# A change to a kernel

A Trainium2 kernel in raw Bass. Each change is traced through the code before it is run; then its result is given, and at the end why.

## The inputs

From the reference program:

~~~python
kernel_name = 'mk_conv_preact_d4_conv_nchw512_r2_907f02'
~~~

The reference program's inputs, by name, type and shape:

~~~text
x: float32 [16, 256, 32, 32]
L0_conv_w: float32 [256, 256]
L0_conv_bias: float32 [256]
L1_conv_w_v: float32 [32, 32, 8]
L1_conv_w1: float32 [16, 32, 8]
L1_conv_gn_gamma: float32 [128]
L1_conv_gn_beta: float32 [128]
L1_conv_w2: float32 [18, 16]
L1_conv_b2: float32 [18]
L2_conv_dw_w: float32 [256, 1, 3, 3]
L2_conv_dw_b: float32 [256]
L2_conv_bn1_g: float32 [256]
L2_conv_bn1_b: float32 [256]
L2_conv_bn1_m: float32 [256]
L2_conv_bn1_v: float32 [256]
L2_conv_pw_w: float32 [256, 256, 1, 1]
L2_conv_pw_b: float32 [256]
L2_conv_bn2_g: float32 [256]
L2_conv_bn2_b: float32 [256]
L2_conv_bn2_m: float32 [256]
L2_conv_bn2_v: float32 [256]
L3_conv_dw_w: float32 [256, 1, 3, 3]
L3_conv_dw_b: float32 [256]
L3_conv_ln_g: float32 [256]
L3_conv_ln_b: float32 [256]
L3_conv_off_w: float32 [256, 288]
L3_conv_off_b: float32 [288]
L3_conv_mask_w: float32 [256, 144]
L3_conv_mask_b: float32 [144]
L3_conv_in_w: float32 [256, 256]
L3_conv_in_b: float32 [256]
L3_conv_out_w: float32 [256, 256]
L3_conv_out_b: float32 [256]
~~~

## The kernel

This version passes the check below. Parts that the changes do not touch are left out, as marked.

~~~python
from contextlib import ExitStack
from itertools import count
import concourse.bass as bass
import numpy as np
from concourse import mybir
F32 = mybir.dt.float32
I32 = mybir.dt.int32
ALU = mybir.AluOpType
ACT = mybir.ActivationFunctionType
AX = mybir.AxisListType
P = 128
B, C, H, W = 16, 256, 32, 32
K = C // P
N = H * W
HALF = N // 2
HR = H // 2
TILES = N // P
TR = P // W
GN_EPS, LN_EPS, BN_EPS = 1e-5, 1e-5, 1e-5
DW_THRESH, PW_THRESH = 4.0, 0.001
TAPS = 9
G = 16
CG = C // G
OM = G * 3 * TAPS
TG = TILES * G
REACH = 3
E = 2 * REACH + 1
R = REACH + 1
D = 2 * R + 1
PADW = W + 2 * R
PADH = H + 2 * R
PIXELS = PADH * PADW
JB = 4
BW = W // JB
SLOTS = BW + 2 * R
HG = JB * G
QROWS = H // 4
Q = QROWS * W
SPAN = D * BW
XROW = D * BW * SLOTS * HG
PAIR = C + CG
FOUND = P
RING = 3
SAVED = 3
POINTS = TAPS * TG
TOP = 16
UNSET = 1000
FAR = 4096
LEAD = 3
END = 1 << 30
STEP = {"gn0": -LEAD, "L0": 3}
for _name, _after, _steps in (("L1", "L0", 16), ("dyn", "L1", 9), ("L2", "dyn", 11), ("pw", "L2", 9), ("L3", "pw", 4),
                              ("ln", "L3", 11), ("om", "ln", 5), ("sparse", "om", 8), ("end", "sparse", 4)):
    STEP[_name] = STEP[_after] + _steps
UNITS = 2 * D
BUILD_AT = [STEP["gn0"] + 2.3] + [STEP["L0"] + i for i in (1, 2, 4, 6, 8, 11)] + [STEP["L1"] + 4.5, STEP["dyn"] + 0.2] \
    + [STEP["L2"] + 3.5, STEP["pw"] + 1, STEP["pw"] + 2, STEP["L3"] + 3.5, STEP["ln"], STEP["ln"] + 2, STEP["ln"] + 3,
       STEP["om"] - 0.1, STEP["om"] + 4]
SECOND_HATS_AT = STEP["dyn"] + 1
FIRST_BAND_AT = STEP["om"] + 6
SAMPLE_AT = [STEP["L1"] + 1.1, STEP["L2"] + 2, STEP["L3"] + 2, STEP["om"] + 5]
RESULT_AT = [STEP["dyn"] + 1.1, STEP["pw"], STEP["ln"] - 1, STEP["end"]]
POINTERS_AT, PLACES_AT, VALUES_AT, TURNED_AT, MIXED_AT = (STEP["L0"] + i for i in (1.5, 4.5, 8.5, 9.5, 11.5))
def weave(*streams):
    at = [next(stream, END) for stream in streams]
    while min(at) < END:
        i = at.index(min(at))
        at[i] = next(streams[i], END)
COLS = {}
_at = 0
for _name, _n in (("q_bias", K), ("dw2_b", K), ("bn1_g", K), ("bn1_b", K), ("bn1_m", K), ("bn1_v", K),
                  ("pw_b", K), ("bn2_g", K), ("bn2_b", K), ("bn2_m", K), ("bn2_v", K), ("dw3_b", K),
                  ("ln_g", K), ("ln_b", K), ("out_b", K), ("t_gamma", 1), ("t_beta", 1),
                  ("dw2", K * TAPS), ("dw3", K * TAPS), ("b2", K * TAPS)):
    COLS[_name] = (_at, _n)
    _at += _n
NCOLS = _at
WTS = {}
_at = 0
for _name, _n in (("w0", C), ("wv", C), ("w1", P), ("pw", C), ("in_w", C), ("om_w", OM), ("out_w", C)):
    WTS[_name] = (_at, _n)
    _at += _n
NWTS = _at
CST = {}
_at = 0
for _name, _n in (("ident", P), ("group8", P), ("mean256", P), ("code", TG), ("tap_code", TAPS), ("earlier", P), ("pixel_code", Q), ("place", TOP), ("ones", TOP), ("group_code", G), ("floor_scale", 5), ("table_at", 3),
                  ("row_at", 2), ("step_scale", 2), ("step_shift", 2), ("partition", TOP), ("minus_e", E),
                  ("half", 2), ("eps", 1)):
    CST[_name] = (_at, _n)
    _at += _n
NCST = _at
def build(nc, x_in, weights_in, wout_in, w2x_in, cols_in, rows_in, consts_in, out, batches=B):
    ctx = ExitStack()
    with ctx:
        def sb(name, shape, dt=F32):
            return ctx.enter_context(nc.sbuf_tensor(name, shape, dt))
        def sem(name):
            return ctx.enter_context(nc.semaphore(name))
        def dram(name, shape):
            return nc.dram_tensor(name, shape, F32, kind="Internal").ap()
# ... lines 101 to 114 left out
        qx = sb("qx", [P, K * (H + 2) * (W + 2)])
        work = sb("work", [P, 4 * N])
        big = sb("big", [P, TILES, C])
        keys = sb("keys", [P, TAPS * TG])
        mout = sb("mout", [P, TAPS * TG])
# ... lines 120 to 122 left out
        spread = sb("spread", [P, 3, D, HG])
        partial = sb("partial", [P, 3 * E * HG + RING * D * HG])
        band = sb("band", [P, QROWS, SLOTS, HG])
        near = sb("near", [P, JB, C])
        samp = sb("samp", [P, 4, Q])
        mixed = sb("mixed", [P, 2, C])
        pixel = sb("pixel", [P, 2])
        onehot = sb("onehot", [P, Q])
        gat = sb("gat", [P, 2, PAIR])
        tops = sb("tops", [P, 2, TOP])
        res = sb("res", [P, K, Q])
        stats = sb("stats", [P, K, 2, 6])
        small = sb("small", [P, 64])
        rs = sb("rs", [P, 176])
        red = sb("red", [P, TG])
        table_idx = sb("table_idx", [P, 3], I32)
        row_idx = sb("row_idx", [P, 2], I32)
        fli = sb("fli", [P, 8], I32)
        zeros = sb("zeros", [P, P])
        tick = sb("tick", [1, 32])
        pdone = sb("pdone", [1, 1])
        runs = sb("runs", [P, 8])
        out_idx = sb("out_idx", [P, 3], I32)
        more_row = sb("more_row", [1, B])
        runs_i = sb("runs_i", [1, 2], I32)
        q = qx[:, 0:K * N].rearrange("p (k n) -> p k n", k=K)
        xvp = qx[:, :].rearrange("p (k h w) -> p k h w", k=K, h=H + 2)
        acc = work[:, 0:K * N].rearrange("p (k n) -> p k n", k=K)
        tr = work[:, K * N:K * N + N]
        e = tr[:, 0:K * C].rearrange("p (k n) -> p k n", k=K)
        et = tr[:, K * C:2 * K * C].rearrange("p (k n) -> p k n", k=K)
        pwm = tr[:, 0:K * C].rearrange("p (k n) -> p k n", k=K)
        tmp = work[:, 3 * N:4 * N].rearrange("p (b n) -> p b n", b=2)
        ranked = work[:, 0:TOP * FOUND].rearrange("p (j r) -> p j r", j=TOP)
        more = work[:, 0:N]
        more_at = work[:, N:2 * N]
        value = tmp[:, 0, 0:C]
        valueT = tmp[:, 0, C:2 * C].rearrange("p (k r) -> p k r", k=K)
        qT = big
        addend = partial[:, 0:3 * E * HG]
        ring = partial[:, 3 * E * HG:].rearrange("p (r n) -> p r n", r=RING)
        xflat = x[:, :, :].rearrange("p k n -> p (k n)")
        def cst_(name):
            a, n = CST[name]
            return cst[:, a:a + n]
        def col(name, i=0, n=1):
            return cols[:, COLS[name][0] + i:COLS[name][0] + i + n]
        def wt(name, k, a=0, n=None):
            s, m = WTS[name]
            return wts[:, k, s + a:s + a + (m if n is None else n)]
        ident = cst_("ident")
        ps = ctx.enter_context(nc.psum_tensor("ps", [P, 8, 512], F32))
        s_load = sem("s_weights_loaded")
        s_x = sem("s_x_loaded")
        s_zero = sem("s_border_zeroed")
        s_zeroed_dram = sem("s_dram_zeroed")
        s_vset = sem("s_vector_setup")
        s_gset = sem("s_pool_setup")
        s_v = sem("s_vector_chain")
        s_a = sem("s_scalar_hats")
        s_gstat = sem("s_channel_stats")
        s_gsum = sem("s_group_stats")
        s_var = sem("s_group_variance")
        s_rstd = sem("s_group_rstd")
        s_norm = sem("s_normed")
        s_q = sem("s_q_psum")
        s_qs = sem("s_q_sbuf")
        s_qt = sem("s_qT_psum")
        s_qta = sem("s_qT_sbuf")
        s_sc = sem("s_scores_psum")
        s_mx = sem("s_score_max")
        s_e = sem("s_exp_scores")
        s_et = sem("s_eT_psum")
        s_ets = sem("s_eT_sbuf")
        s_att = sem("s_attention_psum")
        s_x1 = sem("s_x_after_attention")
        s_t1 = sem("s_t_psum")
        s_tsc = sem("s_t_scale")
        s_tr = sem("s_t_relu")
        s_xv = sem("s_xv_psum")
        s_xvs = sem("s_xv_sbuf")
        s_xvz = sem("s_xv_border_zeroed")
        s_dw0 = sem("s_depthwise_first_tap")
        s_w = sem("s_kernel_psum")
        s_wu = sem("s_kernel_used")
        s_dw = sem("s_depthwise_done")
        s_h = sem("s_h_relu")
        s_pwm = sem("s_pruned_pointwise_weights")
        s_pw = sem("s_pointwise_psum")
        s_h2 = sem("s_h2_relu")
        s_xmid = sem("s_x_before_layer_3")
        s_xmidw = [sem(f"s_x_before_layer_3_in_dram_{i}") for i in range(SAVED)]
        s_flat = sem("s_normed_unbordered")
        s_xpr = sem("s_xproj_psum")
        s_xprs = sem("s_xproj_sbuf")
        s_imgw = [sem(f"s_img_in_dram_{i}") for i in range(SAVED)]
        s_dw3 = sem("s_depthwise3_done")
        s_mean = sem("s_ln_mean_psum")
        s_cent = sem("s_ln_centered")
        s_sq = sem("s_ln_squared")
        s_lvar = sem("s_ln_var_psum")
        s_sd = sem("s_ln_sd")
        s_xhat = sem("s_ln_normed")
        s_gelu = sem("s_gelu")
        s_om = sem("s_om_psum")
        s_oms = sem("s_om_sbuf")
        s_abs = sem("s_offsets_absolute")
        s_msub = sem("s_mask_minus_max")
        s_mexp = sem("s_mask_exp")
        s_keys = sem("s_far_point_keys")
        s_code = sem("s_point_codes")
        s_counted = sem("s_far_points_of_a_partition")
        s_total = sem("s_more_passes_counted")
        s_totals = sem("s_more_passes_psum")
        s_ask = sem("s_more_image_indices")
        s_keysin = sem("s_more_keys_loaded")
        s_row = sem("s_far_points_row_psum")
        s_runs = sem("s_more_passes")
        s_omd = sem("s_offsets_and_mask_in_dram")
        s_rv = sem("s_more_passes_chain")
        s_first = sem("s_first_pass_chain")
        s_cnt = [sem(f"s_points_taken_{i}") for i in range(2)]
# ... lines 245 to 276 left out
        N_LOAD = 6
        PHASE_LOADS = 16 * (QROWS + JB)
        ROWS_A_SLOT = UNITS // RING
        block = ctx.enter_context(nc.Block())
        def bank(b, n=512, at=0):
            return ps[:, b, at:at + n]
        def rows_of(t3, k, half):
            return t3[:, k, 1 + half * HR:1 + (half + 1) * HR, 1:1 + W]
        def shifted(t3, k, i, j, r0=0, nr=H):
            return t3[:, k, r0 + i:r0 + i + nr, j:j + W]
        def wait(eng, semaphore, value):
            if value > 0:
                eng.wait_ge(semaphore, value)
        def slot_of(n):
            return n % SAVED, n // SAVED + 1
        ticks = count()
        def wait_apart(eng, semaphore, value):
            eng.wait_ge(semaphore, value)
            if eng is nc.gpsimd:
                cell = next(ticks)
                eng.tensor_tensor(tick[:, cell:cell + 1], cst_("half")[0:1, 0:1], cst_("half")[0:1, 0:1], ALU.add)
        def run(side, taps, sample):
            for b in range(-1, batches + 1):
                streams = []
                if 0 <= b - 1:
                    streams.append(sample(b - 1))
                if 0 <= b < batches:
                    streams.append(taps(b))
                if b + 1 < batches:
                    streams.append(side(b + 1))
                weave(*streams)
        @block.sync
        def _(sp):
            def load_x(f):
                if f > 0:
                    slot, uses = slot_of(f - 1)
                    sp.wait_ge(s_xmidw[slot], uses * 16)
                sp.dma_start(x[:, :, :], x_in[bass.ds(f, 1)].rearrange("o (k p) n -> p (o k) n", p=P))\
                    .then_inc(s_x, 16)
# ... lines 316 to 338 left out
            def load_band(n, quarter):
                wait(sp, s_s, 4 * n + quarter)
                for yl in range(QROWS):
                    sp.dma_start(band[yl * BW:yl * BW + D * BW, yl, :, :].rearrange("p s h -> p (s h)"),
                                 taps_dram[n % 2, quarter * QROWS + yl]).then_inc(s_bl, 16)
                for j in range(JB):
                    sp.dma_start(near[:, j, :], img_dram[n, quarter * QROWS:quarter * QROWS + 2 * R + QROWS,
                                                         R + j * BW:R + (j + 1) * BW, :]).then_inc(s_bl, 16)
            def side(f):
                yield STEP["L3"] + 1
                slot, uses = slot_of(f)
                sp.wait_ge(s_xmid, f + 1)
                sp.dma_start(xmid_dram[slot], xflat).then_inc(s_xmidw[slot], 16)
                yield STEP["L3"] + 8
                if f == 0:
                    sp.wait_ge(s_zeroed_dram, 16 * fills)
                for t in range(TILES):
                    if t % 2 == 0:
                        yield STEP["L3"] + 8 + t // 2
                    sp.wait_ge(s_xprs, f * TILES + t + 1)
                    sp.dma_start(img_dram[f, R + t * TR:R + (t + 1) * TR, R:R + W, :], big[:, t, :])\
# ... lines 360 to 369 left out
            def taps(n):
                yield STEP["gn0"]
                wait(sp, s_bl, PHASE_LOADS * 4 * (n - 1))
                for u in range(UNITS):
                    yield BUILD_AT[u] + 0.5
# ... lines 375 to 392 left out
            def sample(n):
                slot, uses = slot_of(n)
                for quarter in range(4):
                    at = SAMPLE_AT[quarter]
                    yield at - 1
                    k = 4 * n + quarter
                    wait(sp, s_stored, 16 * k)
                    sp.wait_ge(s_xmidw[slot], uses * 16)
                    sp.dma_start(res[:, :, :], xmid_dram[slot].rearrange("p (k n) -> p k n", k=K)[:, :, quarter * Q:(quarter + 1) * Q])\
# ... lines 402 to 413 left out
        def _(pe):
            pe.wait_ge(s_load, 16 * N_LOAD)
            pe.wait_ge(s_zero, 6)
            def group_stats(stat, c):
                pe.wait_ge(s_gstat, stat)
                pe.matmul(bank(7, c), cst_("group8"), small[:, 0:c], start=True, stop=True).then_inc(s_gsum, 1)
            def product(b, w, t, signal):
                for k in range(K):
                    mm = pe.matmul(bank(b), w(k), t(k), start=(k == 0), stop=(k == K - 1))
                mm.then_inc(signal, 1)
            def half_of(t3, h):
                return lambda k: t3[:, k, h * HALF:(h + 1) * HALF]
            def side(f):
# ... lines 427 to 477 left out
                for i in range(K * TAPS * 2):
                    half, tap, h = i // (2 * TAPS), i // 2 % TAPS, i % 2
                    if i >= 4:
                        pe.wait_ge(s_wu, f * 2 * K * TAPS + i - 3)
                    pe.matmul(bank(4 + i % 4), w2x[:, half, tap, :], tr[:, h * HALF:(h + 1) * HALF],
                              start=True, stop=True).then_inc(s_w, 1)
# ... lines 484 to 523 left out
                yield STEP["sparse"] + 1
                wait(pe, s_res, 4 * (f - 2) + 3)
                first_ranks(0, f)
                pe.wait_ge(s_counted, f + 1)
                pe.matmul(ps[0:1, 2, 16:16 + P], runs[:, 0:1], ident, start=True, stop=True).then_inc(s_row, 1)
            def first_ranks(way, turn):
                pe.wait_ge(s_cnt[way], turn + 1)
                pe.matmul(bank(2, 1), cst_("earlier"), rs[:, 16:17], start=True, stop=True).then_inc(s_base[way], 1)
            def point_list(way, turn):
                pe.wait_ge(s_ranked[way], turn + 1)
                for j in range(TOP):
                    mm = pe.matmul(bank(2, 2, 8), ranked[:, j, :], tops[:, :, j], start=(j == 0), stop=(j == TOP - 1))
                mm.then_inc(s_list[way], 1)
            def turn_values(way, turn):
                pe.wait_ge(s_val[way], turn + 1)
                for k in range(K):
                    mm = pe.transpose(bank(3, FOUND, k * FOUND), value[:, k * P:(k + 1) * P], ident)
                mm.then_inc(s_vt[way], 1)
            def mix_values(way, turn):
                pe.wait_ge(s_vts[way], turn + 1)
                for k in range(K):
                    mm = pe.matmul(bank(2, C, 256), valueT[:, k, :], wt("out_w", k), start=(k == 0), stop=(k == K - 1))
                mm.then_inc(s_u[way], 1)
            def taps(n):
                yield STEP["gn0"] + 2.1
                point_list(0, n)
                yield TURNED_AT
                turn_values(0, n)
                yield MIXED_AT
                mix_values(0, n)
            def sample(n):
                for quarter in range(4):
                    yield SAMPLE_AT[quarter]
                    at = 4 * n + quarter
                    wait(pe, s_samp, at)
                    for b in range(2):
                        pe.matmul(bank(b), zeros[:, :], cst[:, 0:512], start=True, stop=False, skip_group_check=True)
                    pe.wait_ge(s_bl, PHASE_LOADS * (at + 1))
                    for gq in range(4):
                        for j in range(JB):
                            a, z = R if j == 0 else 0, SLOTS - R if j == JB - 1 else SLOTS
                            for s in range(4):
                                g = 4 * gq + s
# ... lines 567 to 573 left out
                    pe.wait_ge(s_oh, at + 1)
                    wait(pe, s_res, at - 1)
                    for half in range(2):
                        o = bank(2 + quarter % 2, Q, half * Q)
                        for gq in range(4):
                            pe.matmul(o, wout[:, gq, half * P:(half + 1) * P], samp[:, gq, :], start=(gq == 0), stop=False)
                        mm = pe.matmul(o, mixed[:, n % 2, half * P:(half + 1) * P], onehot[:, :], start=False, stop=True)
                    mm.then_inc(s_o, 1)
            run(side, taps, sample)
# ... lines 583 to 588 left out
            with pe.Fori(first, end) as it:
# ... lines 590 to 595 left out
                for k in range(K):
                    for h in range(2):
                        if k:
                            pe.wait_ge(s_new, it * 2 * K + h + 1)
                        pe.matmul(bank(2 + h), value[:, k * P:(k + 1) * P], more_at[:, h * HALF:(h + 1) * HALF],
                                  start=True, stop=True).then_inc(s_part, 1)
        @block.vector
        def _(ve):
# ... lines 604 to 630 left out
            ve.wait_ge(s_zero, 6)
            chain, weights_chain = [0], [0]
            def link(ins):
                chain[0] += 1
                ins.then_inc(s_v, 1)
                ve.wait_ge(s_v, chain[0])
            def build(ins):
                weights_chain[0] += 1
                ins.then_inc(s_wb, 1)
                return weights_chain[0]
            def side(f):
# ... lines 642 to 661 left out
                def group_norm(stat, start):
                    yield from moments(lambda k, h: x[:, k, h * HALF:(h + 1) * HALF], K, stat, start)
                def depthwise(dst, w, start, before):
                    ve.wait_ge(s_dw0, before + 2)
                    for tap in range(1, TAPS):
                        for k in range(K):
                            o = dst[:, k, :].rearrange("p (h w) -> p h w", h=H)
                            last = vec.scalar_tensor_tensor(out=o, in0=shifted(xp, k, tap // 3, tap % 3),
                                                            scalar=col(w, k * TAPS + tap), in1=o,
                                                            op0=ALU.mult, op1=ALU.add)
                            if tap == TAPS - 1:
                                last.then_inc(s_dw if w == "dw2" else s_dw3, 1)
                            else:
                                link(last)
                        if tap % 2 == 0:
                            yield start + tap // 2
                yield STEP["gn0"]
                ve.wait_ge(s_x, f * 16 + 16)
                yield from group_norm(f * 5 + 1, STEP["gn0"])
                yield STEP["L0"] + 10
                ve.wait_ge(s_sc, f + 1)
                vec.tensor_reduce(small[:, 32:34], bank(4).rearrange("p (m d) -> p m d", m=K), AX.X, ALU.max,
                                  negate=True).then_inc(s_mx, 1)
                yield STEP["L0"] + 12
                ve.wait_ge(s_e, f * 2 + 2)
                link(vec.reciprocal(small[:, 36:38], small[:, 34:36]))
                for j in range(4):
                    yield STEP["L0"] + 14 + j // 2
                    ve.wait_ge(s_att, f * 4 + j + 1)
                    o = x[:, j // 2, j % 2 * HALF:(j % 2 + 1) * HALF]
                    last = vec.scalar_tensor_tensor(out=o, in0=bank(4 + j), scalar=small[:, 36 + j // 2:37 + j // 2],
                                                    in1=o, op0=ALU.mult, op1=ALU.add)
                last.then_inc(s_x1, 1)
                ve.wait_ge(s_x1, f + 1)
                yield STEP["L1"]
                yield from group_norm(f * 5 + 2, STEP["L1"])
                yield STEP["L1"] + 5
                ve.wait_ge(s_t1, f * 2 + 2)
                yield from moments(lambda k, h: bank(4 + h), 1, f * 5 + 3, STEP["L1"] + 5)
                yield STEP["L1"] + 8
                ve.wait_ge(s_rstd, f * 9 + 5)
                link(vec.tensor_tensor(small[:, 40:41], col("t_gamma"), small[:, 28:29], ALU.mult))
                link(vec.tensor_tensor(small[:, 42:43], small[:, 12:13], small[:, 40:41], ALU.mult))
                vec.tensor_tensor(small[:, 41:42], col("t_beta"), small[:, 42:43], ALU.subtract).then_inc(s_tsc, 1)
                yield STEP["dyn"]
                ve.wait_ge(s_xvz, f + 1)
                ve.wait_ge(s_xvs, f * 4 + 4)
                summed = 0
                for i in range(K * TAPS * 2):
                    half, tap, h = i // (2 * TAPS), i // 2 % TAPS, i % 2
                    if i % 4 == 0:
                        yield STEP["dyn"] + i // 4 + 1
                    wait(ve, s_v, summed)
                    ve.wait_ge(s_w, f * 2 * K * TAPS + i + 1)
                    o = acc[:, half, h * HALF:(h + 1) * HALF]
                    t = o if tap == 0 else tmp[:, h, :]
                    vec.scalar_tensor_tensor(
                        out=t.rearrange("p (h w) -> p h w", w=W), in0=bank(4 + i % 4).rearrange("p (h w) -> p h w", w=W),
                        scalar=col("b2", half * TAPS + tap), in1=shifted(xvp, half, tap // 3, tap % 3, h * HR, HR),
                        op0=ALU.add, op1=ALU.mult).then_inc(s_wu, 1)
                    if h == 1 and tap > 0:
                        ve.wait_ge(s_wu, f * 2 * K * TAPS + i + 1)
                        o = acc[:, half, :]
                        chain[0] += 1
                        summed = chain[0]
                        vec.tensor_tensor(o, o, work[:, 3 * N:4 * N], ALU.add).then_inc(s_v, 1)
                yield STEP["dyn"] + 10
                ve.wait_ge(s_v, summed)
                link(vec.tensor_tensor(xflat, xflat, work[:, 0:K * N], ALU.add))
                yield STEP["L2"]
                yield from group_norm(f * 5 + 4, STEP["L2"])
                yield STEP["L2"] + 4
                yield from depthwise(acc, "dw2", STEP["L2"] + 4, f * 4)
                yield STEP["pw"] - 1
                ve.wait_ge(s_h, f * 2 + 2)
                for k in range(K):
                    last = vec.tensor_reduce(small[:, 44 + k:45 + k], q[:, k, :], AX.X, ALU.max)
                link(last)
                link(vec.tensor_scalar(small[:, 46:48], small[:, 44:46], DW_THRESH, None, ALU.is_ge))
                for k in range(K):
                    vec.tensor_scalar(pwm[:, k, :], wt("pw", k), small[:, 46 + k:47 + k], None, ALU.mult)\
                        .then_inc(s_pwm, 1)
                yield STEP["pw"] + 3
                ve.wait_ge(s_h2, f * 4 + 4)
                for k in range(K):
                    last = vec.tensor_reduce(small[:, 48 + k:49 + k], acc[:, k, :], AX.X, ALU.max)
                link(last)
                link(vec.tensor_scalar(small[:, 50:52], small[:, 48:50], PW_THRESH, None, ALU.is_ge))
                for k in range(K):
                    last = vec.scalar_tensor_tensor(out=x[:, k, :], in0=acc[:, k, :], scalar=small[:, 50 + k:51 + k],
                                                    in1=x[:, k, :], op0=ALU.mult, op1=ALU.add)
                last.then_inc(s_xmid, 1)
                ve.wait_ge(s_xmid, f + 1)
                yield STEP["L3"]
                yield from group_norm(f * 5 + 5, STEP["L3"])
                yield STEP["L3"] + 4
                yield from depthwise(q, "dw3", STEP["L3"] + 4, f * 4 + 2)
                for t in range(TILES):
                    if t % 4 == 0:
                        yield STEP["L3"] + 8 + t // 4
                    if t % 2 == 0:
                        ve.wait_ge(s_xpr, f * 4 + t // 2 + 1)
                    vec.tensor_tensor(big[:, t, :], bank(4 + t // 2, C, t % 2 * C), rows[:, 0:C], ALU.add)\
                        .then_inc(s_xprs, 1)
                yield STEP["ln"] + 1
                ve.wait_ge(s_mean, f * 2 + 2)
                for k in range(K):
                    for h in range(2):
                        o = q[:, k, h * HALF:(h + 1) * HALF]
                        last = vec.tensor_tensor(o, o, bank(4 + h), ALU.subtract)
                    last.then_inc(s_cent, 1)
                yield STEP["ln"] + 4
                ve.wait_ge(s_sd, f * 2 + 2)
                link(vec.reciprocal(tr, tr))
                for k in range(K):
                    vec.tensor_tensor(q[:, k, :], q[:, k, :], tr, ALU.mult).then_inc(s_xhat, 1)
                wait(ve, s_hx, 2 * f)
                wait(ve, s_hy, 2 * f)
                for t in range(TILES):
                    yield STEP["om"] + (t + 1) // 2
# ... lines 782 to 801 left out
                link(vec.tensor_tensor(qx[:, 0:POINTS], keys[:, :], mout[:, :], ALU.max))
                wait(ve, s_omd, f * 112)
                ve.wait_ge(s_code, f + 1)
                link(vec.scalar_tensor_tensor(out=keys[:, :], in0=qx[:, 0:POINTS], scalar=float(REACH), in1=qx[:, POINTS:2 * POINTS],
# ... lines 806 to 814 left out
            scaled, floored, larger = rs[:, 52:57], rs[:, 57:62], rs[:, 62:67]
            tap, cell, across, block, side_of = (floored[:, i:i + 1] for i in range(5))
            group, tile, tap_xy, home = rs[:, 67:68], rs[:, 68:69], rs[:, 69:71], rs[:, 71:73]
            table, pos, flr, spare2 = rs[:, 73:76], rs[:, 76:78], rs[:, 78:80], rs[:, 80:82]
# ... lines 819 to 822 left out
            def floor(dst, src, integer, larger, then):
                then(vec.tensor_copy(integer, src))
                then(vec.tensor_copy(dst, integer))
                then(vec.tensor_tensor(larger, dst, src, ALU.is_gt))
                then(vec.tensor_tensor(dst, dst, larger, ALU.subtract))
            def take(way, turn, then):
                if way:
                    vec.memset(small[0:1, 62:63], 0.0)
                then(vec.max(out=taken[:, 0:8], in_=keys[:, :]))
                then(vec.scalar_tensor_tensor(out=qx[:, 0:POINTS], in0=keys[:, :], scalar=taken[:, 7:8], in1=keys[:, :],
                                              op0=ALU.is_lt, op1=ALU.mult))
                if way:
                    vec.memset(small[0:1, 62:63], 0.0)
                then(vec.max(out=taken[:, 8:16], in_=qx[:, 0:POINTS]))
                vec.scalar_tensor_tensor(out=real, in0=taken, scalar=0.5, in1=cst_("ones"), op0=ALU.is_gt, op1=ALU.mult,
                                         accum_out=count).then_inc(s_cnt[way], 1)
            def rank(way, turn, then):
                ve.wait_ge(s_base[way], turn + 1)
                then(vec.tensor_copy(limit, bank(2, 1)))
                then(vec.tensor_scalar(ranks, cst_("place"), limit, None, ALU.add))
                then(vec.scalar_tensor_tensor(out=ranks, in0=real, scalar=-float(UNSET), in1=ranks, op0=ALU.mult, op1=ALU.add))
                vec.tensor_tensor(ranked, cst_("pixel_code")[:, 0:FOUND].rearrange("p (o r) -> p o r", o=1).broadcast_to([P, TOP, FOUND]),
                                  ranks.rearrange("p (j o) -> p j o", o=1).broadcast_to([P, TOP, FOUND]), ALU.is_equal)\
                    .then_inc(s_ranked[way], 1)
            def point_at(way, turn, then):
# ... lines 848 to 860 left out
                then(vec.scalar_tensor_tensor(out=group, in0=cell, scalar=-float(G), in1=ordinal, op0=ALU.mult, op1=ALU.add))
                then(vec.scalar_tensor_tensor(out=tile, in0=tap, scalar=-8.0, in1=cell, op0=ALU.mult, op1=ALU.add))
                then(vec.scalar_tensor_tensor(out=block, in0=tap, scalar=-2.0, in1=block, op0=ALU.mult, op1=ALU.add))
                then(vec.scalar_tensor_tensor(out=home[:, 0:1], in0=tile, scalar=float(BW), in1=side_of, op0=ALU.mult, op1=ALU.add))
                then(vec.scalar_tensor_tensor(out=home[:, 0:1], in0=block, scalar=float(TR - JB * BW), in1=home[:, 0:1],
                                              op0=ALU.mult, op1=ALU.add))
                then(vec.scalar_tensor_tensor(out=home[:, 1:2], in0=side_of, scalar=-float(H), in1=point[:, 1:2],
                                              op0=ALU.mult, op1=ALU.add))
                then(vec.scalar_tensor_tensor(out=tap_xy[:, 1:2], in0=across, scalar=-3.0, in1=tap, op0=ALU.mult, op1=ALU.add))
                then(vec.tensor_copy(tap_xy[:, 0:1], across))
                then(vec.scalar_tensor_tensor(out=tap_xy, in0=tap_xy, scalar=-1.0, in1=home, op0=ALU.add, op1=ALU.add))
            def pixels_at(way, turn, then):
# ... lines 873 to 877 left out
                then(vec.scalar_tensor_tensor(out=lin, in0=lin, scalar=float(G), in1=group, op0=ALU.mult, op1=ALU.add))
                then(vec.tensor_scalar(lin, lin, offset if way else float(turn * PIXELS * G), None, ALU.add))
                vec.tensor_scalar(row_idx[:, :], cst_("row_at"), lin, float(CG), ALU.add, ALU.mult)\
                    .then_inc(s_idx[way], 1)
# ... lines 882 to 890 left out
            def far_values(way, turn, then):
                corner = lambda k: gat[:, k // 2, k % 2 * C:k % 2 * C + CG]
                then(vec.tensor_scalar(values, corner(0), weight4[:, 0:1], None, ALU.mult))
                for k in range(1, 4):
                    then(vec.scalar_tensor_tensor(out=values, in0=corner(k), scalar=weight4[:, k:k + 1], in1=values,
                                                  op0=ALU.mult, op1=ALU.add))
                vec.tensor_tensor(value.rearrange("p (g c) -> p g c", g=G),
                                  hit.rearrange("p (g o) -> p g o", o=1).broadcast_to([P, G, CG]),
                                  values.rearrange("p (o c) -> p o c", o=1).broadcast_to([P, G, CG]), ALU.mult)\
                    .then_inc(s_val[way], 1)
            def keep_turned(way, turn):
                ve.wait_ge(s_vt[way], turn + 1)
                vec.tensor_copy(tmp[:, 0, C:2 * C], bank(3, K * FOUND)).then_inc(s_vts[way], 1)
            def new_limit(then):
                then(vec.tensor_scalar(hit, ranks, FOUND - 0.5, float(FAR), ALU.is_gt, ALU.mult))
                then(vec.tensor_tensor(hit, hit, taken, ALU.add))
                then(vec.tensor_reduce(limit, hit, AX.X, ALU.min))
            def links_of(semaphore, passes, per):
                k = [0]
                def then(ins):
                    k[0] += 1
                    ins.then_inc(semaphore, 1)
                    ve.wait_ge(semaphore, passes * per + k[0])
                return then, k
# ... lines 915 to 945 left out
            def rows_of_weights(n):
                for u in range(UNITS):
# ... lines 948 to 950 left out
                    if u % D == 0:
                        ve.wait_ge(s_hx, 2 * n + half + 1)
                        mask = om[:, 2, :, half * HG:(half + 1) * HG].rearrange("p (o m) a -> p o m a", o=1)
                        ve.wait_ge(s_wb, build(vec.tensor_tensor(hatx[:, :, :, :], hatx[:, :, :, :],
                                                                 mask.broadcast_to([P, E, TAPS, HG]), ALU.mult)))
                        ve.wait_ge(s_hy, 2 * n + half + 1)
                    near_i = [i for i in range(3) if abs(dx - (i - 1)) <= REACH]
                    def multiply(i, o):
                        ex = dx - (i - 1) + REACH
                        cells = hatx[:, ex, 3 * i:3 * i + 3, :].rearrange("p j (o a) -> p j o a", o=1).broadcast_to([P, 3, E, HG])
                        return build(vec.tensor_tensor(o, haty[:, :, 3 * i:3 * i + 3, :].rearrange("p e j a -> p j e a"),
                                                       cells, ALU.mult))
# ... lines 963 to 973 left out
                    o = ring[:, r, :].rearrange("p (d a) -> p d a", d=D)
                    wait(ve, s_w2[r], 16 * TR * (at // RING))
                    ve.wait_ge(s_wb, build(vec.tensor_tensor(o, spread[:, 0, :, :], spread[:, 1, :, :], ALU.add)))
                    vec.tensor_tensor(o, o, spread[:, 2, :, :], ALU.add).then_inc(s_wrow, 1)
                    ve.wait_ge(s_wrow, at + 1)
            def taps(n):
                streams = [far_points(n), rows_of_weights(n)]
                at = [next(stream, END) for stream in streams]
                while min(at) < END:
                    i = at.index(min(at))
                    yield at[i]
                    at[i] = next(streams[i], END)
            def sample(n):
                for quarter in range(4):
                    yield SAMPLE_AT[quarter] + 0.5
                    at = 4 * n + quarter
                    wait(ve, s_o, at)
                    vec.tensor_scalar(onehot[:, :], cst_("pixel_code"), float(quarter * Q), pixel[:, n % 2:n % 2 + 1],
                                      ALU.add, ALU.is_equal).then_inc(s_oh, 1)
# ... lines 993 to 1060 left out
        def _(ac):
# ... lines 1062 to 1064 left out
            absolutes = [0]
            def hats(n, half):
                wait(ac, s_wrow, n * UNITS + half * D)
                for c, hat, signal in ((0, hatx, s_hx), (1, haty, s_hy)):
                    for i in range(E):
                        absolutes[0] += 1
                        act.activation(hat[:, i, :, :], om[:, c, :, half * HG:(half + 1) * HG], ACT.Abs,
                                       bias=cst_("minus_e")[:, i:i + 1]).then_inc(s_a, 1)
                    ac.wait_ge(s_a, absolutes[0])
                    flat = hat[:, :, :, :].rearrange("p e m a -> p (e m a)")
                    act.activation(flat, flat, ACT.Relu, bias=1.0, scale=-1.0).then_inc(signal, 1)
            def side(f):
                def group_norm(i, start):
                    yield start + 3
                    ac.wait_ge(s_rstd, f * 9 + (2, 4, 7, 9)[i])
                    for k in range(K):
                        last = act.activation(xp[:, k, 1:1 + H, 1:1 + W], x[:, k, :].rearrange("p (h w) -> p h w", h=H),
                                              ACT.Identity, bias=small[:, 54 + k:55 + k], scale=small[:, 28 + k:29 + k])
                    last.then_inc(s_norm, 1)
                def first_tap(dst, w, bias, i):
                    ac.wait_ge(s_norm, f * 4 + i)
                    for k in range(K):
                        act.activation(dst[:, k, :].rearrange("p (h w) -> p h w", h=H), shifted(xp, k, 0, 0), ACT.Identity,
                                       bias=0.0 if bias is None else col(bias, k), scale=col(w, k * TAPS)).then_inc(s_dw0, 1)
                yield from group_norm(0, STEP["gn0"] - 1)
                for j in range(4):
                    yield STEP["L0"] + 1 + j
                    ac.wait_ge(s_q, f * 4 + j + 1)
                    act.activation(q[:, j // 2, j % 2 * HALF:(j % 2 + 1) * HALF], bank(4 + j), ACT.Identity,
                                   bias=col("q_bias", j // 2)).then_inc(s_qs, 1)
                yield STEP["L0"] + 5
# ... lines 1096 to 1110 left out
                def keep_xv(j, b):
                    ac.wait_ge(s_xv, f * 4 + j + 1)
                    act.activation(rows_of(xvp, j // 2, j % 2), bank(b).rearrange("p (h w) -> p h w", w=W),
                                   ACT.Copy).then_inc(s_xvs, 1)
# ... lines 1115 to 1120 left out
                act.activation(tr, ps[:, 4:6, :].rearrange("p b n -> p (b n)"), ACT.Relu, bias=small[:, 41:42],
                               scale=small[:, 40:41]).then_inc(s_tr, 1)
                yield STEP["dyn"]
                keep_xv(3, 4)
                yield from group_norm(2, STEP["L2"])
                first_tap(acc, "dw2", None, 3)
                yield STEP["pw"] - 2
                for k in range(K):
                    ac.wait_ge(s_dw, f * 2 + k + 1)
                    act.activation(q[:, k, :], acc[:, k, :], ACT.Relu, bias=col("dw2_b", k), scale=col("bn1_g", k))\
                        .then_inc(s_h, 1)
                for j in range(4):
                    yield STEP["pw"] + 1 + j // 2
                    ac.wait_ge(s_pw, f * 4 + j + 1)
                    act.activation(acc[:, j // 2, j % 2 * HALF:(j % 2 + 1) * HALF], bank(4 + j), ACT.Relu,
                                   bias=col("pw_b", j // 2), scale=col("bn2_g", j // 2)).then_inc(s_h2, 1)
                yield from group_norm(3, STEP["L3"])
                first_tap(q, "dw3", "dw3_b", 4)
                for k in range(K):
                    act.activation(acc[:, k, :].rearrange("p (h w) -> p h w", h=H), xp[:, k, 1:1 + H, 1:1 + W], ACT.Copy)\
                        .then_inc(s_flat, 1)
                yield STEP["ln"] + 1
                ac.wait_ge(s_xpr, f * 4 + 4)
                for k in range(K):
                    ac.wait_ge(s_cent, f * 2 + k + 1)
                    act.activation(acc[:, k, :], q[:, k, :], ACT.Square).then_inc(s_sq, 1)
                yield STEP["ln"] + 3
                for h in range(2):
                    ac.wait_ge(s_lvar, f * 2 + h + 1)
                    act.activation(tr[:, h * HALF:(h + 1) * HALF], bank(4 + h), ACT.Sqrt, bias=cst_("eps"))\
                        .then_inc(s_sd, 1)
                yield STEP["ln"] + 4
                for k in range(K):
                    ac.wait_ge(s_xhat, f * 2 + k + 1)
                    act.activation(acc[:, k, :].rearrange("p (x y) -> p y x", x=W), q[:, k, :].rearrange("p (y x) -> p y x", x=W),
                                   ACT.Gelu, bias=col("ln_b", k), scale=col("ln_g", k)).then_inc(s_gelu, 1)
                yield STEP["om"] + 6
                wait(ac, s_omd, f * 112)
                ac.wait_ge(s_msub, f + 1)
                mask = om[:, 2, :, :].rearrange("p m a -> p (m a)")
# ... lines 1161 to 1168 left out
            def taps(n):
                yield SECOND_HATS_AT
                hats(n, 1)
            def sample(n):
                for quarter in range(4):
                    yield SAMPLE_AT[quarter] + 3
                    at = 4 * n + quarter
                    ac.wait_ge(s_s, at + 1)
                    wait(ac, s_o, at)
                    act.activation(samp[:, :, :].rearrange("p g n -> p (g n)"), ps[:, 0:2, :].rearrange("p b n -> p (b n)"),
                                   ACT.Copy).then_inc(s_samp, 1)
            run(side, taps, sample)
        @block.gpsimd
        def _(po):
            pool = nc.gpsimd
            po.wait_ge(s_vset, 2)
            po.wait_ge(s_load, 16 * N_LOAD)
            for bn in ("bn1", "bn2"):
                pool.tensor_tensor(col(bn + "_v", 0, K), col(bn + "_v", 0, K), cst_("half")[:, 0:K], ALU.pow)\
                    .then_inc(s_gset, 1)
            po.wait_ge(s_vset, 12)
            def side(f):
                def rstd(stat, c):
                    done = f * 9 + {1: 0, 2: 2, 3: 4, 4: 5, 5: 7}[stat]
                    po.wait_ge(s_var, f * 5 + stat)
                    pool.tensor_tensor(small[:, 28:28 + c], small[:, 24:24 + c], cst_("half")[:, 0:c], ALU.pow)\
                        .then_inc(s_rstd, 1)
                    if stat != 3:
                        po.wait_ge(s_rstd, done + 1)
                        pool.tensor_tensor(small[:, 54:54 + c], small[:, 52:52 + c], small[:, 28:28 + c], ALU.mult)\
                            .then_inc(s_rstd, 1)
                yield STEP["gn0"] + 2
                rstd(1, K)
                yield STEP["L1"]
                po.wait_ge(s_x1, f + 1)
                pool.memset(qx[:, :], 0.0).then_inc(s_xvz, 1)
                yield STEP["L1"] + 2
                rstd(2, K)
                yield STEP["L1"] + 7
                rstd(3, 1)
                yield STEP["L2"] + 2
                rstd(4, K)
                yield STEP["L3"] + 2
                rstd(5, K)
                yield STEP["om"] + 1
                po.wait_ge(s_gelu, f * 2 + 2)
                pool.tensor_tensor(qx[:, POINTS:2 * POINTS].rearrange("p (m a) -> p m a", m=TAPS),
                                   cst_("code").rearrange("p (o a) -> p o a", o=1).broadcast_to([P, TAPS, TG]),
                                   cst_("tap_code").rearrange("p (m o) -> p m o", o=1).broadcast_to([P, TAPS, TG]), ALU.add)\
                    .then_inc(s_code, 1)
            points = img_dram.rearrange("s y x (c o) -> (s y x c) o", o=1)
            def gather_table(tables, signal):
                for c in range(3):
                    pool.indirect_dma_start(out=rs[:, 73 + c:74 + c], out_offset=None, in_=tables,
                                            in_offset=bass.IndirectOffsetOnAxis(ap=table_idx[:, c:c + 1], axis=0)).then_inc(signal, 16)
            def landed(count, signal, value):
                po.wait_ge(s_gat, count)
                pool.memset(pdone[:, :], 0.0).then_inc(signal, 1)
                po.inc_swdge_sem([s_gat], [count], mode="sub")
                wait_apart(po, signal, value)
            def gather_pixels(signal):
                for yk in range(2):
                    pool.indirect_dma_start(out=gat[:, yk, :], out_offset=None, in_=points,
                                            in_offset=bass.IndirectOffsetOnAxis(ap=row_idx[:, yk:yk + 1], axis=0)).then_inc(signal, 16)
            def taps(n):
                slot, uses = slot_of(n)
                yield POINTERS_AT
                po.wait_ge(s_omd, (n + 1) * 112)
                po.wait_ge(s_ptr[0], n + 1)
                gather_table(om_now[n % 2].rearrange("c p (n o) -> (c p n) o", o=1), s_got[0])
                yield PLACES_AT
                po.wait_ge(s_imgw[slot], uses * 16 * TILES)
                po.wait_ge(s_idx[0], n + 1)
                gather_pixels(s_gd[0])
            def nothing(n):
                yield END
            run(side, taps, nothing)
            po.wait_ge(s_stored, batches * 4 * 16)
            po.wait_ge(s_runs, 2)
            all_keys = keys_dram.rearrange("s p n -> (s p) n")
            tables = om_dram.rearrange("s c p (n o) -> (s c p n) o", o=1)
            planes = out.rearrange("s c n -> (s c) n")
            first = po.value_load(runs_i[0:1, 0:1], min_val=0, max_val=1 << 20)
            end = po.value_load(runs_i[0:1, 1:2], min_val=0, max_val=1 << 20)
            with po.Fori(first, end) as it:
                wait_apart(po, s_ask, it + 1)
                pool.indirect_dma_start(out=keys[:, :], out_offset=None, in_=all_keys,
                                        in_offset=bass.IndirectOffsetOnAxis(ap=out_idx[:, 0:1], axis=0)).then_inc(s_gat, 16)
                landed(16, s_keysin, it + 1)
                wait_apart(po, s_ptr[1], it + 1)
                gather_table(tables, s_gat)
                landed(48, s_got[1], it + 1)
                wait_apart(po, s_idx[1], it + 1)
                gather_pixels(s_gat)
                landed(32, s_gd[1], it + 1)
                wait_apart(po, s_onehot, it + 1)
                for k in range(K):
                    rows_at = bass.IndirectOffsetOnAxis(ap=out_idx[:, 1 + k:2 + k], axis=0)
                    pool.indirect_dma_start(out=more, out_offset=None, in_=planes, in_offset=rows_at).then_inc(s_gat, 16)
                    landed(16, s_old, it * K + k + 1)
                    wait_apart(po, s_new, it * 2 * K + 2 * k + 2)
                    pool.indirect_dma_start(out=planes, out_offset=rows_at, in_=more, in_offset=None).then_inc(s_gat, 16)
                    landed(16, s_back, it * K + k + 1)
            pool.memset(pdone[:, :], 0.0).then_inc(s_more, 1)
MORE_LINKS = 64
def consts():
    out = np.zeros((P, NCST), np.float32)
    def put(name, value):
        a, n = CST[name]
        out[:, a:a + n] = value
# ... lines 1279 to 1295 left out
    put("minus_e", REACH - np.arange(E))
    put("half", -0.5)
    put("eps", LN_EPS)
    return out
PERMS = ((0, 1, 2, 3, 4, 5, 6, 7), (3, 0, 1, 2, 5, 6, 7, 4), (2, 3, 0, 1, 6, 7, 4, 5), (1, 2, 3, 0, 7, 4, 5, 6),
         (4, 5, 6, 7, 0, 1, 2, 3), (5, 6, 7, 4, 3, 0, 1, 2), (6, 7, 4, 5, 2, 3, 0, 1), (7, 4, 5, 6, 1, 2, 3, 0))
def tap_perms():
    a = np.arange(TAPS).reshape(3, 3)
    turned = [a, np.rot90(a, 1), np.rot90(a, 2), np.rot90(a, 3),
              np.rot90(a.T, 3), np.rot90(a.T, 2), np.rot90(a.T, 1), a.T]
    return np.stack([t.reshape(-1) for t in turned])
def lay_out(inp):
    a = {k: np.asarray(v) for k, v in inp.items()}
    def chunks(w):
        return w.reshape(K, P, -1)
    def d4(w):
        perms = np.array(PERMS)
        full = w[:, :, perms]
        return full.transpose(1, 3, 0, 2).reshape(w.shape[1] * 8, w.shape[0] * 8)
# ... lines 1315 to 1320 left out
    parts = {"w0": a["L0_conv_w"].T, "wv": d4(a["L1_conv_w_v"]), "w1": d4(a["L1_conv_w1"]),
             "pw": a["L2_conv_pw_w"].reshape(C, C).T, "in_w": a["L3_conv_in_w"], "om_w": om_w, "out_w": a["L3_conv_out_w"]}
    weights = np.concatenate([chunks(parts[name]) for name in WTS], 2)
    perm = tap_perms()
# ... lines 1325 to 1330 left out
    b2 = np.tile(b2.transpose(1, 0, 2).reshape(8, K * TAPS), (P // 8, 1))
    def two(v):
        return v.reshape(K, P).T
    def taps(w):
        return w.reshape(K, P, TAPS).transpose(1, 0, 2).reshape(P, K * TAPS)
# ... lines 1336 to 1344 left out
    rows = np.tile(np.concatenate([a["L3_conv_in_b"], om_b])[None], (P, 1))
# ... lines 1346 to 1349 left out
def kernel(**inputs):
    import concourse.bacc as bacc
    from concourse.bass_utils import run_bass_kernel_spmd as run
    arrays = lay_out(inputs)
    nc = bacc.Bacc("TRN2", target_bir_lowering=False, num_devices=1)
    args = {k: nc.dram_tensor(k, v.shape, F32, kind="ExternalInput").ap() for k, v in arrays.items()}
    out = nc.dram_tensor("out", (B, C, N), F32, kind="ExternalOutput").ap()
    build(nc, out=out, **args)
    r = run(nc, [arrays], core_ids=[0])
    return r.results[0]["out"].reshape(B, C, H, W)
~~~

## The check

Each version is built for the chip and then run in the instruction-level simulator with its race detector on. The run must end, and the outputs must be finite and agree with the reference within bounds. A version can fail by a data race, a semaphore race, a deadlock, NaN or inf, wrong values, a read of memory that it has not written, or a refusal by the build. The simulator fills memory that was never written with NaN and refuses most reads of bytes that still belong to an earlier tile.

## Change 1, to the kernel above

~~~diff
--- before.py
+++ after.py
@@ -54,7 +54,7 @@
     STEP[_name] = STEP[_after] + _steps
 UNITS = 2 * D
 BUILD_AT = [STEP["gn0"] + 2.3] + [STEP["L0"] + i for i in (1, 2, 4, 6, 8, 11)] + [STEP["L1"] + 4.5, STEP["dyn"] + 0.2] \
-    + [STEP["L2"] + 3.5, STEP["pw"] + 1, STEP["pw"] + 2, STEP["L3"] + 3.5, STEP["ln"], STEP["ln"] + 2, STEP["ln"] + 3,
+    + [STEP["dyn"] + 6.5, STEP["dyn"] + 8.5, STEP["L2"] + 3.5, STEP["pw"] + 1, STEP["L3"] + 3.5, STEP["ln"], STEP["ln"] + 2,
        STEP["om"] - 0.1, STEP["om"] + 4]
 SECOND_HATS_AT = STEP["dyn"] + 1
 FIRST_BAND_AT = STEP["om"] + 6
@@ -159,6 +159,7 @@
         value = tmp[:, 0, 0:C]
         valueT = tmp[:, 0, C:2 * C].rearrange("p (k r) -> p k r", k=K)
         qT = big
+        products = (work[:, 3 * N:4 * N], big[:, 0:4, :].rearrange("p t n -> p (t n)"))
         addend = partial[:, 0:3 * E * HG]
         ring = partial[:, 3 * E * HG:].rearrange("p (r n) -> p r n", r=RING)
         xflat = x[:, :, :].rearrange("p k n -> p (k n)")
@@ -202,6 +203,7 @@
         s_xv = sem("s_xv_psum")
         s_xvs = sem("s_xv_sbuf")
         s_xvz = sem("s_xv_border_zeroed")
+        s_added = sem("s_tap_products_added")
         s_dw0 = sem("s_depthwise_first_tap")
         s_w = sem("s_kernel_psum")
         s_wu = sem("s_kernel_used")
@@ -706,27 +708,22 @@
                 yield STEP["dyn"]
                 ve.wait_ge(s_xvz, f + 1)
                 ve.wait_ge(s_xvs, f * 4 + 4)
-                summed = 0
+                adds = f * K * (TAPS - 1)
                 for i in range(K * TAPS * 2):
                     half, tap, h = i // (2 * TAPS), i // 2 % TAPS, i % 2
                     if i % 4 == 0:
                         yield STEP["dyn"] + i // 4 + 1
-                    wait(ve, s_v, summed)
                     ve.wait_ge(s_w, f * 2 * K * TAPS + i + 1)
                     o = acc[:, half, h * HALF:(h + 1) * HALF]
-                    t = o if tap == 0 else tmp[:, h, :]
+                    if tap > 0:
+                        wait(ve, s_added, adds + half * (TAPS - 1) + tap - len(products))
+                    t = o if tap == 0 else products[tap % 2][:, h * HALF:(h + 1) * HALF]
                     vec.scalar_tensor_tensor(
                         out=t.rearrange("p (h w) -> p h w", w=W), in0=bank(4 + i % 4).rearrange("p (h w) -> p h w", w=W),
                         scalar=col("b2", half * TAPS + tap), in1=shifted(xvp, half, tap // 3, tap % 3, h * HR, HR),
                         op0=ALU.add, op1=ALU.mult).then_inc(s_wu, 1)
-                    if h == 1 and tap > 0:
-                        ve.wait_ge(s_wu, f * 2 * K * TAPS + i + 1)
-                        o = acc[:, half, :]
-                        chain[0] += 1
-                        summed = chain[0]
-                        vec.tensor_tensor(o, o, work[:, 3 * N:4 * N], ALU.add).then_inc(s_v, 1)
                 yield STEP["dyn"] + 10
-                ve.wait_ge(s_v, summed)
+                ve.wait_ge(s_added, adds + K * (TAPS - 1))
                 link(vec.tensor_tensor(xflat, xflat, work[:, 0:K * N], ALU.add))
                 yield STEP["L2"]
                 yield from group_norm(f * 5 + 4, STEP["L2"])
@@ -1206,6 +1203,14 @@
                 rstd(2, K)
                 yield STEP["L1"] + 7
                 rstd(3, 1)
+                for half in range(K):
+                    for tap in range(1, TAPS):
+                        i = half * 2 * TAPS + 2 * tap + 1
+                        yield STEP["dyn"] + i // 4 + 1.1
+                        po.wait_ge(s_wu, f * 2 * K * TAPS + i + 1)
+                        added = f * K * (TAPS - 1) + half * (TAPS - 1) + tap - 1
+                        wait(po, s_added, added)
+                        pool.tensor_tensor(acc[:, half, :], acc[:, half, :], products[tap % 2], ALU.add).then_inc(s_added, 1)
                 yield STEP["L2"] + 2
                 rstd(4, K)
                 yield STEP["L3"] + 2
~~~

### Trace

1. Hunks in order.
- `BUILD_AT`: entries 9 to 15, times of second-half ring units. Touches `hatx`, `haty`, `ring`, `s_wrow`, `s_w2`, `s_hx`, `s_hy`.
- `products`: a pair of [P, 1024] views, `work[:, 3*N:4*N]` and `big[:, 0:4, :]` flattened.
- `s_added`: one new semaphore.
- Vector dyn loop: the product target is now `products[tap % 2]`. The vector add and its `s_v` and `s_wu` waits go; waits on `s_added` come in.
- Pool `side`: 16 adds per image into `acc[:, half, :]`, waiting on `s_wu` and `s_added` and incrementing `s_added`.

2. `BUILD_AT` numbers. `STEP` gives L0=3, L1=19, dyn=28, L2=39, pw=48, L3=52, ln=63, om=68, sparse=76. The second half becomes 34.5, 36.5, 42.5, 49, 55.5, 63, 65, 67.9, 72. That is nine values, increasing, and the first nine are unchanged, so the list still has `UNITS` = 18 entries.

3. Is unit 9 now too early for its hats? `SECOND_HATS_AT` is 29 on the scalar engine. There `hats(n, 1)` waits `s_wrow >= n*18 + 9`, which unit 8 (vector, 28.2) supplies. Before it comes `keep_xv(3, 4)` at 28; the next scalar side step is the norm at L2+3 = 42. Unit 9 at 34.5 does `ve.wait_ge(s_hx, 2 * n + half + 1)`, that is 2n+2, and later the same for `s_hy`. Correctness rests on these waits, not on the times, and their producer sits at 29. Closed.

4. Can ring reuse deadlock after the move? `wait(ve, s_w2[r], 16 * TR * (at // RING))` needs the DMAs of the unit three back. With 18 a multiple of 3, units 9, 10, 11, 12 need units 6, 7, 8, 9. The sync queue reaches those at `BUILD_AT[u] + 0.5` = 14.5, 24, 28.7, 35; the consumers sit at 34.5, 36.5, 42.5, 49. The last, unit 17 at 72, needs unit 14 at 63.5. Every producer comes earlier in the woven order. The printed sync waits near the move (sample at 19.1 and 40) do not lean on units 9 to 11 of this image. Parts of sync `taps`, sync `sample` and `rows_of_weights` are left out; nothing printed makes a cycle.

5. Shapes and engine of the Pool add. `big[:, 0:4, :]` is 4*256 = 1024 columns; `acc[:, half, :]` is 1024; both are float32 in SBUF. The Trainium skill's GPSIMD page bars PSUM and names no bar to an SBUF elementwise add. The PSUM operand, `bank(4 + i % 4)`, stays on the vector engine. No SBUF is added. The operands are legal.

6. Are both product halves, and tap 0, complete when Pool reads? Pool uses i = half*18 + 2*tap + 1 and waits `s_wu >= f*36 + i + 1`.
- First add, f=0: half 0, tap 1, i=3, value 4: tap 0 h=0,1 and tap 1 h=0,1.
- Middle: half 1, tap 1, i=21, value 22: covers i=18,19 (tap 0 into `acc` half 1) and i=20,21.
- Last: half 1, tap 8, i=35, value 36, the whole image.
The only increments are one per vector product, and the skill calls that queue strict FIFO, so the count names a prefix. Closed by `po.wait_ge(s_wu, ...)`.

7. Can the vector engine overwrite a product still being read? Add number k = half*8 + tap - 1 reads `products[tap % 2]`. The vector wait is `adds + half*8 + tap - 2`.
- f=0 tap 1: -1, skipped by `wait`; tap 2: 0, skipped. Both buffers are fresh.
- tap 3 (big): value 1, add 0 finished.
- half 1 tap 1 (big): value 7, adds 0 to 6 finished; add 6 is half 0 tap 7, the previous reader of big.
- half 1 tap 2 (work): value 8, add 7 (tap 8) finished.
- half 1 tap 8: value 14, add 13 (tap 6) finished.
- f=1 tap 1: value 15, already met by the final wait of image 0.
The half boundary, after an unbuffered tap 0, is covered.

8. Successive Pool adds read and write the same `acc`. The GPSIMD page warns that consecutive Pool instructions are no barrier between cores. Here `wait(po, s_added, added)` demands every previous add, and each core stays on its own partitions. The counts are f*16 + 0 … 15, one producer, no clear, so no semaphore race.

9. Who owns `big` before tap 1? It is `qT` in L0. The vector side waits `s_sc >= f+1` at L0+10 and `s_att >= 4f+4` before dyn, both raised on PE, where matmuls finish in order; score reads of `qT` are thus over. The previous image's DMA reads of `big[:, t, :]` must precede the `qT` write that the scores consumed; the evacuation lines in `side` are left out, but the tap 1 write follows that write through `s_sc`. After dyn, the L3 write `vec.tensor_tensor(big[:, t, :], ...)` follows `ve.wait_ge(s_added, adds + 16)`, so all Pool reads are done.

10. Who owns `work[:, 3*N:4*N]`? `value` and `valueT` live there at 11.5 to 14.5, long before dyn, as with the earlier target `tmp[:, h, :]`; `far_points` is partly left out and its order against dyn is not altered. Its next write, in the following image, comes after the `s_added` wait on the same vector stream. `tr`, which feeds the kernel matmuls, is `work[:, 2N:3N]` and is disjoint.

11. What did the removed waits protect? The `s_v` wait protected the product buffer and the final `acc`; `s_added` replaces both. `chain[0]` lost its increments together with the matching `then_inc(s_v, 1)`, so `link` still balances. The `xflat` add reads `acc` after f*16 + 16 adds, and add 15 itself followed `s_wu` = 36(f+1). PE bank reuse through `s_wu` is untouched.

12. Cycle between Pool and vector? Vector tap t waits for add t-2; Pool's add t-2 waits for products already issued. On Pool, the work ahead includes `rstd(3, 1)` at L1+7 = 26 and the gathers at 4.5 and 7.5, fed by pre-dyn work. `rstd(4, K)` at 41 follows the last add at dyn+9.1 = 37.1, and the vector's L2 statistics follow the adds. No cycle. The add order per element is the same, so the values match.

13. Weighing. No fault was found. The riskiest new access is the product write into `big` while Pool may be reading it, closed by `wait(ve, s_added, adds + half * (TAPS - 1) + tap - len(products))`, with `s_att` closing it against `qT`. The residual risk lies in left-out sync and vector lines around the moved units. The forecast is a pass.

Verdict before the run: it passes the check (chance of passing: 90 in 100).

### Result

The version passed the check. It also gave the right result on a Trainium2 chip.

## Why change 1 passed

A near version failed with a data race:

~~~text
RaceCondition: Single-core race (core 0)
WRITE(big) without proper synchronization with prior op READ(big) which is Pool instruction #14, but this WRITE is only synchronized with Pool instructions through #13.
Prior Instruction I-26975 :  PL TensorTensor wait:S[s_kernel_used]>=4 out=[dt.float32@work_set:[[4096, 128], [1, 1024]]] in=[dt.float32@work_set:[[4096, 128], [1, 1024]], dt.float32@big_set:[[2048, 128], [1, 1024]]] op=AluOpType.add  update:S[s_tap_products_added]++1
[cut]
~~~

From that version to this one:

~~~diff
--- before.py
+++ after.py
@@ -717,5 +717,5 @@
                     o = acc[:, half, h * HALF:(h + 1) * HALF]
                     if tap > 0:
-                        wait(ve, s_added, adds + half * (TAPS - 1) + tap - 1 - len(products))
+                        wait(ve, s_added, adds + half * (TAPS - 1) + tap - len(products))
                     t = o if tap == 0 else products[tap % 2][:, h * HALF:(h + 1) * HALF]
                     vec.scalar_tensor_tensor(
~~~

The riskiest place is the pair of product buffers. The vector engine fills `products[tap % 2]` while Pool adds the previous tap, so tap t reuses the buffer that the add of tap t-2 reads. The line that keeps it right is `wait(ve, s_added, adds + half * (TAPS - 1) + tap - len(products))`. At image 0, half 0, tap 3 it gives 3 - 2 = 1: the tap 1 add must finish before `big` is written again.

The near version subtracted one more. Tap 3 gave 0, and `wait` skips zero, so nothing ordered that write after the first add. The message names this read: a Pool add with `wait:S[s_kernel_used]>=4`, reading `work` and `big` and incrementing `s_tap_products_added`. The value 4 is `f * 2 * K * TAPS + i + 1` with f = 0 and i = 3, so half 0, tap 1. The message says the write is ordered only through Pool instruction #13, while the read is #14. It does not print the writing instruction; tap 3 is likely.

The deciding rule comes from the code and the message: a buffer of a ring of two needs a count that includes its last reader. In the kernel before the change, `wait(ve, s_v, summed)` protected the single buffer.

The trace in hindsight. The forecast was right. Step 7 decided it: it ran the count by hand and found 1 at tap 3, 7 and 8 at the half boundary, 14 at the last tap and 15 at the next image, each covering the previous reader of that buffer. Step 6 closed the opposite direction with 4, 22 and 36. 

Steps 4, 9 and 10 rested partly on left-out lines: the sync ring DMAs, the score matmuls and their signals, and `far_points`. The pass finds no race or deadlock there in the simulator, and the chip run gave the right result.

To carry over. When an accumulation moves to another engine behind a ring of product buffers, compute the reuse wait for the first trip that reuses a slot and at the restart of the inner loop, and check that the count includes the add that last read that slot. A helper that skips zero turns a count one too low into no wait at the first reuse.
